# A change to a kernel

A Trainium2 kernel in Tile for eight cores. Each change is traced through the code before it is run; then its result is given, and at the end why.

## The inputs

From the reference program:

~~~python
kernel_name = 'mk_decoder_preln_d1_seqx_r4_c810b8'
~~~

The reference program's inputs, by name, type and shape, before any split over the cores:

~~~text
x: bfloat16 [4, 512, 512]
ctx_512: bfloat16 [4, 512, 128]
L0_attn_w_norm: bfloat16 [512]
L0_attn_W_in: bfloat16 [2576, 512]
L0_attn_w_conv: bfloat16 [1024, 1, 4]
L0_attn_dt_bias: bfloat16 [16]
L0_attn_A_log: bfloat16 [16]
L0_attn_W_h2i: bfloat16 [1024, 16]
L0_attn_W_out: bfloat16 [512, 1024]
L0_ffn_gate_w: bfloat16 [512, 16]
L0_ffn_expert_bias: bfloat16 [16]
L0_ffn_shared_gate_w: bfloat16 [512, 256]
L0_ffn_shared_up_w: bfloat16 [512, 256]
L0_ffn_shared_down_w: bfloat16 [256, 512]
L0_ffn_experts_gate_up: bfloat16 [16, 512, 512]
L0_ffn_experts_down: bfloat16 [16, 256, 512]
~~~

## The kernel

This version passes the check below. Parts that the changes do not touch are left out, as marked.

~~~python
import concourse.bass as bass
import concourse.tile as tile
from concourse import mybir
from concourse.dve_ops import TENSOR_MUL_SAT, TENSOR_SCALAR_MUL_SAT
from concourse.masks import make_identity
from concourse.replica_groups import get_cc_xor_peer_info
BF = mybir.dt.bfloat16
F32 = mybir.dt.float32
I32 = mybir.dt.int32
F16 = mybir.dt.float16
AF = mybir.ActivationFunctionType
OP = mybir.AluOpType
AX = mybir.AxisListType
GROUPS = [list(range(8))]
BIG = 3.0e38
LN_EPS = 1e-5
RMS_EPS = 1.1920929e-07
def input_shard_spec():
    return {
        "x": (("core_a", "core_b"), None, None),
        "ctx_512": (("core_a", "core_b"), None, None),
    }
def kernel(tc, ins, outs):
# ... lines 24 to 27 left out
    const = tc.alloc_tile_pool(name="const", bufs=1)
    def T(shape, dt, name):
        return const.tile(shape, dt, name=name)
    early = tc.alloc_tile_pool(name="early", bufs=1)
    def E(shape, dt, name):
        return early.tile(shape, dt, name=name)
# ... lines 34 to 80 left out
    gw = T([128, 4, 16], BF, "gw")
# ... lines 82 to 84 left out
    NE = 9
    GU = T([128, NE + 1, 4, 512], BF, "GU")
    DN = T([128, NE + 1, 2, 512], BF, "DN")
# ... lines 88 to 90 left out
    def load_experts(lo, hi):
        for e in range(lo, hi):
            nc.sync.dma_start(out=GU[:, e, :, :], in_=ins["L0_ffn_experts_gate_up"][e, :, :].rearrange("(k p) f -> p k f", p=128))
            nc.sync.dma_start(out=DN[:, e, :, :], in_=ins["L0_ffn_experts_down"][e, :, :].rearrange("(k p) d -> p k d", p=128))
# ... lines 95 to 97 left out
    identf = T([128, 128], F32, "identf")
    make_identity(nc, identf[:])
    ident = T([128, 128], BF, "ident")
# ... lines 101 to 110 left out
    ones = T([128, 128], BF, "ones")
    nc.vector.memset(ones[:], 1.0)
    ci = T([1, 40], I32, "ci")
    for i, v in ((32, 1), (33, 256), (34, 4), (35, 2), (36, 768), (37, 260)):
        nc.vector.memset(ci[:, i : i + 1], v)
    cmin = T([1, 32], F32, "cmin")
# ... lines 117 to 122 left out
    iot2 = T([128, 512], F16, "iot2")
    sgs = [T([128, 2, 260], BF, "sg%d" % i) for i in range(3)]
# ... lines 125 to 128 left out
    gwf = T([128, 4, 16], F32, "gwf")
# ... lines 130 to 175 left out
    KT = T([128, 4, 2, 512], BF, "KT")
    def evac(eng, out_ap, in_ap):
        if eng == "v":
            nc.vector.tensor_copy(out=out_ap, in_=in_ap)
        else:
            nc.scalar.copy(out=out_ap, in_=in_ap)
    ps1 = tc.alloc_tile_pool(name="ps1", bufs=1, space=bass.MemoryType.PSUM)
    def trp(shape, name="tr"):
        return ps1.tile(shape, BF, name=name, tag="tr", bufs=3)
    def mmp(shape, name="mm"):
        return ps1.tile(shape, F32, name=name, tag="mm", bufs=4)
# ... lines 187 to 221 left out
    pm = ps1.tile([128, 512], F32, name="pm", tag="pm", bufs=1)
    def xi(t):
        p = mmp([128, 512])
        for k in range(4):
            nc.tensor.matmul(p[:], lhsT=WxiT[:, k, t * 128 : (t + 1) * 128], rhs=xnT[:, k, :], start=(k == 0), stop=(k == 3))
        evac("v", xip[:, t, 4:516], p[:])
    def conv(t):
        pc = mmp([128, 512])
        for j in range(4):
            nc.tensor.matmul(pc[:], lhsT=diag[:, t * 4 + j, :], rhs=xip[:, t, 1 + j : 513 + j], start=(j == 0), stop=(j == 3))
        nc.scalar.activation(out=xs_i[:, t, :], in_=pc[:], func=AF.Silu)
    def mean(t):
        nc.tensor.matmul(pm[:], lhsT=selm[:, t, :, :].rearrange("p h n -> p (h n)"), rhs=xs_i[:, t, :], start=(t == 0), stop=(t == 3))
    def wz_T(q, eng):
        pt = trp([128, 4, 2, 128])
        for k in range(4):
            for r in range(2):
                nc.tensor.transpose(pt[:, k, r, :], Wz[:, 2 * q + r, k * 128 : (k + 1) * 128], ident[:])
        evac(eng, WzT[:, :, q * 256 : (q + 1) * 256].rearrange("p k (r c) -> p k r c", r=2), pt[:])
    zs = E([128, 8, 256], BF, "zs")
    def z_proj(q):
        p = mmp([128, 2, 256])
        for r in range(2):
            it = 2 * q + r
            for k in range(4):
                nc.tensor.matmul(
                    p[:, r, :], lhsT=WzT[:, k, it * 128 : (it + 1) * 128], rhs=xnT[:, k, bass.ds(s_pe * 256, 256)],
                    start=(k == 0), stop=(k == 3),
                )
        nc.scalar.activation(out=zs[:, 2 * q : 2 * q + 2, :], in_=p[:], func=AF.Silu)
    def wo_T(q, eng):
        pt = trp([128, 2, 4, 128])
        for r in range(2):
            it = 2 * q + r
            for t in range(4):
                nc.tensor.transpose(pt[:, r, t, :], Wo[:, t, it * 128 : (it + 1) * 128], ident[:])
        evac(eng, WoT[:, 2 * q : 2 * q + 2, :], pt[:].rearrange("p r t c -> p r (t c)"))
    def wh_T(hg, eng):
        pt = trp([8, 8, 128])
        for it in range(8):
            nc.tensor.transpose(pt[:, it, :], Wh[:, it, hg * 8 : (hg + 1) * 8], ident[:])
        evac(eng, WhT[:, hg, :], pt[:].rearrange("p t c -> p (t c)"))
# ... lines 264 to 279 left out
    nc.gpsimd.memset(ctxp[:, :, :, 16:32], 0.0)
    nc.gpsimd.memset(ctxp[:, :, :, 16:17], 1.0)
    nc.gpsimd.tensor_copy(out=ctxp[:, :, :, 0:16], in_=ctx[:].rearrange("p t (h d) -> p t h d", d=16))
    ksq = E([128, 4, 128], F32, "ksq")
    nc.gpsimd.tensor_tensor(out=ksq[:], in0=ctx[:], in1=ctx[:], op=OP.mult)
    x1 = T([128, 2, 512], F32, "x1")
    qp = T([128, 2, 2, 4, 4, 32], BF, "qp")
    V = T([128, 4, 8, 17], BF, "V")
    nc.gpsimd.tensor_copy(out=V[:], in_=ctxp[:, :, :, 0:17])
    nc.gpsimd.tensor_copy(out=gwf[:], in_=gw[:])
    nc.gpsimd.tensor_scalar(out=ebf[:], in0=ebias[:], scalar1=0.5, scalar2=None, op0=OP.add)
    nc.gpsimd.affine_select(
        out=tri[:], in_=ones[:], pattern=[[1, 128]], compare_op=OP.is_ge, fill=0.0, base=0, channel_multiplier=-1
    )
    nc.gpsimd.iota(iot1[:], pattern=[[1, 16]], base=0, channel_multiplier=0, allow_small_or_imprecise_dtypes=True)
    nc.gpsimd.iota(iot2[:], pattern=[[1, 512]], base=1, channel_multiplier=0, allow_small_or_imprecise_dtypes=True)
    for a in sgs:
        nc.gpsimd.memset(a[:], 0.0)
    onef = E([128, 128], F32, "onef")
    nc.gpsimd.memset(onef[:], 1.0)
# ... lines 300 to 328 left out
    py = mmp([8, 512])
# ... lines 330 to 383 left out
    def keys():
        pt = trp([128, 2, 4, 128])
        for j in range(2):
            for kt in range(4):
                nc.tensor.transpose(pt[:, j, kt, :], ctxp[:, kt, 4 * j : 4 * j + 4, :].rearrange("p h c -> p (h c)"), ident[:])
        for r in range(4):
            evac("a", KT[32 * r : 32 * r + 32, r, :, :], pt[32 * r : 32 * r + 32].rearrange("p j t c -> p j (t c)"))
# ... lines 391 to 394 left out
    def inv_std(rs, var, eps):
        nc.vector.tensor_scalar(out=rs, in0=var, scalar1=eps[0], scalar2=eps[1], op0=OP.mult, op1=OP.add)
        nc.gpsimd.tensor_tensor(out=rs, in0=rs, in1=nhalf[:, 0:1], op=OP.pow)
    def out_proj(t):
        po = mmp([128, 512])
        for it in range(8):
            nc.tensor.matmul(po[:], lhsT=gT[:, it, t * 128 : (t + 1) * 128], rhs=WoT[:, it, :], start=(it == 0), stop=(it == 7))
        nc.vector.tensor_tensor(out=x1[:, t, :], in0=po[:], in1=xres[:, t, :], op=OP.add)
    def queries(t):
        nc.vector.bn_stats(out=st1[:, t, :], in_=x1[:, t, :])
        nc.vector.bn_aggr(out=mv1[:, t, :], in_=st1[:, t, :])
        inv_std(rs1[:, t : t + 1], mv1[:, t, 1:2], (16.0, 16.0 * LN_EPS))
        for j in range(2):
            nc.vector.tensor_scalar(
                out=qp[:, t, j, :, :, 0:16].rearrange("p g r d -> p r g d"),
                in0=x1[:, t, j * 256 : (j + 1) * 256].rearrange("p (r g d) -> p r g d", r=4, g=4),
                scalar1=mv1[:, t, 0:1], scalar2=rs1[:, t : t + 1], op0=OP.subtract, op1=OP.mult,
            )
    def q_transposes(t, tp):
        for j in range(2):
            for g in range(4):
                nc.tensor.transpose(tp[:, j, g, :], qp[:, t, j, g, :, :].rearrange("p r c -> p (r c)"), ident[:])
        nc.vector.tensor_copy(out=qT[:, t, :, :, :], in_=tp[:])
# ... lines 418 to 425 left out
    on, k256, k4, k2, k768, k260 = nc.values_load_multi_w_load_instructions(
        ci[0:1, 32:38], engines=engs, min_val=1, max_val=768, skip_runtime_bounds_check_because="constants"
    )[1]
# ... lines 429 to 432 left out
    ps2 = tc.alloc_tile_pool(name="ps2", bufs=1, space=bass.MemoryType.PSUM, reuse_waits="tile")
    x2 = T([128, 2, 512], F32, "x2")
    pp = tc.alloc_tile_pool(name="pp", bufs=1, reuse_waits="tile")
    def L(shape, dt, name):
        return pp.tile(shape, dt, name=name)
    GU2 = L([128, 16 - NE, 4, 512], BF, "GU2")
    DN2 = L([128, 16 - NE, 2, 512], BF, "DN2")
    for e in range(NE, 16):
        nc.sync.dma_start(out=GU2[:, e - NE, :, :], in_=ins["L0_ffn_experts_gate_up"][e, :, :].rearrange("(k p) f -> p k f", p=128))
        nc.sync.dma_start(out=DN2[:, e - NE, :, :], in_=ins["L0_ffn_experts_down"][e, :, :].rearrange("(k p) d -> p k d", p=128))
    W = [(GU, DN, e) if e < NE else (GU2, DN2, e - NE) for e in range(16)]
    st2 = L([128, 2, 8, 6], F32, "st2")
    mv2 = L([128, 2, 2], F32, "mv2")
    rs2 = L([128, 2], F32, "rs2")
    rh2 = L([128, 2], F32, "rh2")
    x2T = L([128, 2, 4, 128], F32, "x2T")
    hb = L([128, 2, 4, 128], BF, "hb")
    hT = L([128, 4, 256], BF, "hT")
    sco = L([128, 2, 16], F32, "sco")
    cen = L([128, 2, 16], F32, "cen")
    lgt = L([128, 2, 16], F32, "lgt")
    bia = L([128, 2, 16], F32, "bia")
# ... lines 455 to 458 left out
    after = L([128, 2, 2, 16], F32, "after")
    sel = L([128, 2, 32], BF, "sel")
    comb = L([128, 2, 2, 16], F32, "comb")
    wsl = L([128, 2, 2], F32, "wsl")
    den = L([128, 2], F32, "den")
    def small(shape, name, dt=F32):
        return ps2.tile(shape, dt, name=name, tag="O", bufs=2)
    PTs, Os = {}, {}
    def scores(t, kv, gp):
        j, r = kv // 4, kv % 4
        S = ps2.tile([128, 4, 2, 128], F32, name="S", tag="S", bufs=3)
        for kt in range(4):
            nc.tensor.matmul(
                S[:, kt, :, :], lhsT=KT[:, r, j, kt * 128 : (kt + 1) * 128],
                rhs=qT[:, t, j, 2 * gp : 2 * gp + 2, :], start=True, stop=True,
            )
        PT = pp.tile([128, 4, 2, 128], BF, name="PT", tag="PT", bufs=3)
        nc.scalar.activation(out=PT[:], in_=S[:], func=AF.Exp)
        PTs[t, kv, gp] = PT
    def values(t, kv, gp):
        if gp == 0:
            Os[t, kv] = small([128, 4, 17], "O")
        O, PT = Os[t, kv], PTs.pop((t, kv, gp))
        for g in range(2):
            for kt in range(4):
                nc.tensor.matmul(
                    O[:, 2 * gp + g, :], lhsT=PT[:, kt, g, :], rhs=V[:, kt, kv, :], start=(kt == 0), stop=(kt == 3)
                )
        if gp == 0:
            return
        rd = pp.tile([128, 4, 1], F32, name="rd", tag="rd", bufs=2)
        nc.vector.reciprocal(out=rd[:], in_=O[:, :, 16:17])
        at = pp.tile([128, 4, 16], F32, name="at", tag="at", bufs=2)
        nc.vector.tensor_tensor(out=at[:], in0=O[:, :, 0:16], in1=rd[:].to_broadcast([128, 4, 16]), op=OP.mult)
        c = slice(kv * 64, (kv + 1) * 64)
        nc.vector.tensor_tensor(out=x2[:, t, c], in0=x1[:, t, c], in1=at[:].rearrange("p g d -> p (g d)"), op=OP.add)
        nc.vector.bn_stats(out=st2[:, t, kv, :], in_=x2[:, t, c])
        if kv % 2:
            k = kv // 2
            px = small([128, 144], "px")
            nc.tensor.transpose(px[:, 0:128], x2[:, t, k * 128 : (k + 1) * 128], identf[:])
            nc.vector.tensor_copy(out=x2T[:, t, k, :], in_=px[:, 0:128])
            pxs[t, k] = px
    pxs = {}
    def logits(t, k):
        plg = pxs.pop((t, k))[:, 128:144]
        nc.tensor.matmul(plg, lhsT=x2T[:, t, k, :], rhs=gwf[:, k, :], start=True, stop=True)
        if k == 0:
            nc.vector.tensor_copy(out=lgt[:, t, :], in_=plg)
        elif k < 3:
            nc.vector.tensor_tensor(out=lgt[:, t, :], in0=lgt[:, t, :], in1=plg, op=OP.add)
        return plg
    def route(t):
        nc.vector.bn_aggr(out=mv2[:, t, :], in_=st2[:, t, :, :].rearrange("p a b -> p (a b)"))
        inv_std(rs2[:, t : t + 1], mv2[:, t, 1:2], (1.0, LN_EPS))
        nc.gpsimd.tensor_scalar(out=rh2[:, t : t + 1], in0=rs2[:, t : t + 1], scalar1=-0.5, scalar2=None, op0=OP.mult)
        nc.vector.scalar_tensor_tensor(
            out=cen[:, t, :], in0=gcs[:], scalar=mv2[:, t, 0:1], in1=lgt[:, t, :], op0=OP.mult, op1=OP.subtract
        )
        plg = logits(t, 3)
        nc.vector.tensor_tensor(out=cen[:, t, :], in0=cen[:, t, :], in1=plg, op=OP.subtract)
        nc.scalar.activation(out=sco[:, t, :], in_=cen[:, t, :], func=AF.Tanh, scale=rh2[:, t : t + 1])
        nc.vector.scalar_tensor_tensor(
            out=bia[:, t, :], in0=sco[:, t, :], scalar=0.5, in1=ebf[:], op0=OP.mult, op1=OP.add
        )
        nc.vector.max(out=m8[:, t, :], in_=bia[:, t, :])
        nc.vector.max_index(out=i8[:, t, :], in_max=m8[:, t, :], in_values=bia[:, t, :])
        nc.vector.tensor_copy(out=i8f[:, t, 0:2], in_=i8[:, t, 0:2])
        nc.vector.tensor_tensor(
            out=oh[:, t, :, :], in0=iot1[:].unsqueeze(1).to_broadcast([128, 2, 16]),
            in1=i8f[:, t, 0:2].unsqueeze(2).to_broadcast([128, 2, 16]), op=OP.is_equal,
        )
        nc.vector.tensor_tensor(
            out=after[:, t, :, :], in0=iot1[:].unsqueeze(1).to_broadcast([128, 2, 16]),
            in1=i8f[:, t, 0:2].unsqueeze(2).to_broadcast([128, 2, 16]), op=OP.is_gt,
        )
        nc.vector.tensor_tensor(out=sel[:, t, 0:16], in0=oh[:, t, 0, :], in1=oh[:, t, 1, :], op=OP.add)
        nc.vector.tensor_tensor(out=sel[:, t, 16:32], in0=after[:, t, 0, :], in1=after[:, t, 1, :], op=OP.add)
    def hidden(t):
        nc.vector.tensor_scalar(
            out=hb[:, t, :, :], in0=x2[:, t, :].rearrange("p (k d) -> p k d", k=4), scalar1=mv2[:, t, 0:1],
            scalar2=rs2[:, t : t + 1], op0=OP.subtract, op1=OP.mult,
        )
        ph = small([128, 4, 128], "ph", BF)
        for k in range(4):
            nc.tensor.transpose(ph[:, k, :], hb[:, t, k, :], ident[:])
        if t:
            nc.scalar.copy(out=hT[:, :, t * 128 : (t + 1) * 128], in_=ph[:])
        else:
            nc.vector.tensor_copy(out=hT[:, :, t * 128 : (t + 1) * 128], in_=ph[:])
    def weights(t):
        nc.vector.tensor_scalar(out=sco[:, t, :], in0=sco[:, t, :], scalar1=0.5, scalar2=0.5, op0=OP.mult, op1=OP.add)
        nc.vector.tensor_tensor(
            out=comb[:, t, :, :], in0=oh[:, t, :, :], in1=sco[:, t, :].unsqueeze(1).to_broadcast([128, 2, 16]), op=OP.mult
        )
        nc.vector.tensor_reduce(out=wsl[:, t, :], in_=comb[:, t, :, :], axis=AX.X, op=OP.add)
        nc.vector.tensor_tensor(out=den[:, t : t + 1], in0=wsl[:, t, 0:1], in1=wsl[:, t, 1:2], op=OP.add)
        nc.vector.tensor_scalar(out=den[:, t : t + 1], in0=den[:, t : t + 1], scalar1=1e-20, scalar2=None, op0=OP.add)
        nc.vector.reciprocal(out=den[:, t : t + 1], in_=den[:, t : t + 1])
        nc.vector.tensor_scalar(out=wsl[:, t, :], in0=wsl[:, t, :], scalar1=den[:, t : t + 1], scalar2=None, op0=OP.mult)
    def guard(t):
        with tc.If(unsafe):
            for j in range(2):
                for g in range(4):
                    for r in range(4):
                        pS = ps2.tile([128, 512], F32, name="pS", tag="S", bufs=3)
                        nc.tensor.matmul(pS[:], lhsT=qT[:, t, j, g, :], rhs=KT[:, r, j, :], start=True, stop=True)
                        nc.vector.tensor_reduce(out=rmx[:, j, g, r : r + 1], in_=pS[:], axis=AX.X, op=OP.max)
            nc.vector.tensor_scalar(
                out=qp[:, t, :, :, :, 16].rearrange("p b c d -> p (b c) d"), in0=rmx[:].rearrange("p b c d -> p (b c) d"),
                scalar1=-1.0, scalar2=None, op0=OP.mult,
            )
            q_transposes(t, small([128, 2, 4, 128], "tq", BF))
    q_transposes(0, small([128, 2, 4, 128], "tq", BF))
    guard(0)
    queries(1)
    q_transposes(1, small([128, 2, 4, 128], "tq", BF))
    units = [(t, kv, gp) for t in range(2) for kv in range(8) for gp in range(2)]
    for i, unit in enumerate(units):
        scores(*unit)
        if i == 5:
            guard(1)
        if i:
            values(*units[i - 1])
        if i > 1:
            t, kv, gp = units[i - 2]
            if gp == 1 and kv % 2 and kv < 7:
                logits(t, kv // 2)
        if i >= 15:
            g, d, e = (W + [(GU, DN, NE)])[i - 15]
            nc.tensor.keepalive_nop([nc.tensor.lower_ap(g[:, e, 3, 508:512]), nc.tensor.lower_ap(d[:, e, 1, 508:512])])
        if i == 20:
            route(0)
            hidden(0)
            weights(0)
    values(*units[-1])
    route(1)
    hidden(1)
    ps2.release()
    ps3 = tc.alloc_tile_pool(name="ps3", bufs=1, space=bass.MemoryType.PSUM, reuse_waits="tile")
    def bank(tag, bufs, name, shape=(128, 4, 128), dt=F32):
        return ps3.tile(list(shape), dt, name=name, tag=tag, bufs=bufs)
    B = [ps3.tile([128, 2, 256], F32, name="B%d" % i, tag="B%d" % i, bufs=1) for i in range(6)]
    YY = ps3.tile([128, 4, 256], F32, name="YY", tag="YY", bufs=1)
    Bf = [b[:].rearrange("p a b -> p (a b)") for b in B]
    YYf = YY[:].rearrange("p a b -> p (a b)")
    xs2 = L([128, 4, 768], BF, "xs2")
    xg = [L([128, 4, 256], BF, "xg%d" % i) for i in range(3)]
    YT = L([128, 4, 768], BF, "YT")
    P = L([128, 2, 512], BF, "P")
    P1 = L([128, 2, 512], BF, "P1")
    PW = L([128, 2, 512], BF, "PW")
    PW1 = L([128, 2, 512], BF, "PW1")
    prod = L([128, 2, 2, 16], F32, "prod")
    pj = L([128, 2, 2], F32, "pj")
    Q = L([128, 2, 4, 128], BF, "Q")
    Yb = L([128, 4, 512], BF, "Yb")
    mine = L([128, 2, 512], BF, "mine")
    aS = L([128, 2, 256], BF, "aS")
    nc.gpsimd.memset(xs2[:, :, 512:514], 0.0)
    engs = [mybir.EngineType.PE, mybir.EngineType.DVE, mybir.EngineType.Activation]
    sp = [nc.tensor.shape_register(e) for e in range(16)]
    sa = [nc.scalar.shape_register(e) for e in range(32)]
    sv = [nc.vector.shape_register(e) for e in range(32)]
    aTs = [L([128, 2, 256], BF, "aT%d" % i) for i in range(3)]
    s_x, s_up, s_silu, s_mul, s_down, s_put, s_as, s_q, s_qe, s_yt, s_ye, s_yv, s_acc, s_mine = [
        tc.alloc_semaphore("s_" + n)
        for n in ("x", "up", "silu", "mul", "down", "put", "as", "q", "qe", "yt", "ye", "yv", "acc", "mine")
    ]
    def pattern(eng, regs, e, rows):
        eng.move_shape(regs, [[(on, cnt[e]), r, (on, on), (on, on)] for r in rows])
    def copy(out, in_):
        return nc.vector.custom_op(TENSOR_SCALAR_MUL_SAT, out=out, in0=in_, s0=1.0, s1=1.0, imm2=BIG)
    def fetch(e):
        r = sv[4 * (e % 4) : 4 * (e % 4) + 4]
        pattern(nc.vector, r, e, [(k768, k4), (k256, k4), (k260, k2), (k256, k2)])
        if e >= 3:
            nc.vector.wait_ge(s_up, e - 2)
        copy(xg[e % 3][:].shape_from_register(r[1]), xs2[:, :, bass.ds(off_v[e], 256)].shape_from_register(r[0])).then_inc(s_x, 1)
    def up(e):
        nc.tensor.wait_ge(s_x, e + 1)
        if e >= 3:
            nc.tensor.wait_ge(s_mul, e - 2)
        for m in range(4):
            for k in range(4):
                i = nc.tensor.matmul(
                    B[e % 3 * 2 + m // 2][:, m % 2, :].shape_from_register(sp[e]),
                    lhsT=W[e][0][:, W[e][2], k, m * 128 : (m + 1) * 128],
                    rhs=xg[e % 3][:, k, :].shape_from_register(sp[e]), start=(k == 0), stop=(k == 3),
                )
        i.then_inc(s_up, 1)
    def act(e):
        sg = sgs[e % 3][:, :, 0:256]
        pattern(nc.scalar, [sa[2 * e], sa[2 * e + 1]], e, [(k256, k2), (k260, k2)])
        nc.scalar.wait_ge(s_up, e + 1)
        nc.scalar.activation(
            out=sg.shape_from_register(sa[2 * e + 1]), in_=B[e % 3 * 2][:].shape_from_register(sa[2 * e]), func=AF.Silu
        ).then_inc(s_silu, 1)
    def mul(e):
        r = sv[4 * (e % 4) : 4 * (e % 4) + 4]
        nc.vector.wait_ge(s_silu, e + 1)
        if e >= 3:
            nc.vector.wait_ge(s_down, e - 2)
        nc.vector.custom_op(
            TENSOR_MUL_SAT, out=aTs[e % 3][:].shape_from_register(r[3]), in0=B[e % 3 * 2 + 1][:].shape_from_register(r[3]),
            in1=sgs[e % 3][:, :, 0:256].shape_from_register(r[2]), s0=BIG, s1=-BIG,
        ).then_inc(s_mul, 1)
    def halves(e):
        if e < 14:
            return [YY[:, m, :] for m in range(4)]
        return [B[2 * (e - 13) + m // 2][:, m % 2, :] for m in range(4)]
    def down(e):
        Y = halves(e)
        nc.tensor.wait_ge(s_mul, e + 1)
        if 0 < e < 14:
            nc.tensor.wait_ge(s_put, e)
        for m in range(4):
            for k in range(2):
                i = nc.tensor.matmul(
                    Y[m].shape_from_register(sp[e]), lhsT=W[e][1][:, W[e][2], k, m * 128 : (m + 1) * 128],
                    rhs=aTs[e % 3][:, k, :].shape_from_register(sp[e]), start=(k == 0), stop=(k == 1),
                )
        i.then_inc(s_down, 1)
    def place(e):
        r = sv[4 * (e % 4) : 4 * (e % 4) + 4]
        nc.vector.wait_ge(s_down, e + 1)
        if e < 14:
            copy(YT[:, :, bass.ds(off_v[e], 256)].shape_from_register(r[0]), YY[:].shape_from_register(r[1])).then_inc(s_put, 1)
            return
        if e == 14:
            for q in (14, 15):
                pattern(nc.vector, sv[16 + 2 * (q - 14) : 18 + 2 * (q - 14)], q, [(k768, k2), (k256, k2)])
        h = sv[16 + 2 * (e - 14) : 18 + 2 * (e - 14)]
        for a in range(2):
            i = copy(
                YT[:, 2 * a : 2 * a + 2, bass.ds(off_v[e], 256)].shape_from_register(h[0]),
                B[2 * (e - 13) + a][:].shape_from_register(h[1]),
            )
        i.then_inc(s_put, 1)
    with tc.manual_schedule(engines=set(engs)):
        pos = Bf[0][:, 0:32].rearrange("p (t e) -> p t e", t=2)
        cn = Bf[1][0:1, 0:32]
        for t in range(2):
            nc.tensor.matmul(cn, lhsT=ones[:, 0:1], rhs=sel[:, t, :], start=(t == 0), stop=(t == 1))
        for t in range(2):
            nc.tensor.matmul(pos[:, t, :], lhsT=tri[:], rhs=sel[:, t, 0:16], start=True, stop=False)
            if t:
                nc.tensor.matmul(pos[:, t, :], lhsT=ones[:], rhs=sel[:, 0, 0:16], start=False, stop=False)
            for t2 in range(2):
                nc.tensor.matmul(pos[:, t, :], lhsT=ones[:], rhs=sel[:, t2, 16:32], start=False, stop=(t2 == 1))
        nc.vector.tensor_tensor(out=ci[:, 0:32], in0=cn, in1=cmin[:], op=OP.max)
        nc.vector.tensor_tensor(out=prod[:], in0=oh[:], in1=pos.unsqueeze(2).to_broadcast([128, 2, 2, 16]), op=OP.mult)
        nc.vector.tensor_reduce(
            out=pj[:].rearrange("p t j -> p (t j)"), in_=prod[:].rearrange("p t j e -> p (t j) e"), axis=AX.X, op=OP.add
        )
        for t in range(2):
            nc.vector.tensor_scalar(out=P1[:, t, :], in0=iot2[:], scalar1=pj[:, t, 0:1], scalar2=None, op0=OP.is_equal)
            nc.vector.scalar_tensor_tensor(
                out=P[:, t, :], in0=iot2[:], scalar=pj[:, t, 1:2], in1=P1[:, t, :], op0=OP.is_equal, op1=OP.add
            )
        weights(1)
        for t in range(2):
            for j in range(2):
                nc.gpsimd.tensor_scalar(
                    out=(PW, PW1)[j][:, t, :], in0=iot2[:], scalar1=pj[:, t, j : j + 1], scalar2=wsl[:, t, j : j + 1],
                    op0=OP.is_equal, op1=OP.mult,
                )
            nc.gpsimd.tensor_tensor(out=PW[:, t, :], in0=PW[:, t, :], in1=PW1[:, t, :], op=OP.add)
        def shared(m):
            for k in range(4):
                nc.tensor.matmul(
                    YY[:, m, :], lhsT=GU[:, NE, k, m * 128 : (m + 1) * 128], rhs=hT[:, k, :], start=(k == 0), stop=(k == 3)
                )
        shared(0)
        shared(1)
        vals = nc.values_load_multi_w_load_instructions(
            ci[0:1, 0:32], engines=engs, min_val=0, max_val=512, skip_runtime_bounds_check_because="counts and offsets"
        )[1]
        cnt, off_v = vals[0:16], vals[16:32]
        for e in range(16):
            pattern(nc.tensor, [sp[e]], e, [(on, on)])
        sh = pp.tile([128, 2, 256], BF, name="sh", tag="sh", bufs=1)
        nc.scalar.activation(out=sh[:], in_=YY[:, 0:2, :], func=AF.Silu)
        shared(2)
        shared(3)
        for k in range(4):
            for t in range(2):
                nc.tensor.matmul(Bf[2 + k], lhsT=hb[:, t, k, :], rhs=P[:, t, :], start=(t == 0), stop=(t == 1))
            evac("va"[k % 2], xs2[:, k, 0:512], Bf[2 + k])
        done = {
            (s_as, 1): [],            (s_x, 16): [xs2], (s_up, 16): list(xg), (s_silu, 16): [], (s_mul, 16): list(sgs),
            (s_down, 16): aTs + [GU, DN, GU2, DN2], (s_put, 16): [YT], (s_q, 1): [PW], (s_qe, 1): [Q], (s_yt, 4): [],
            (s_ye, 2): [], (s_yv, 2): [Yb], (s_acc, 2): [], (s_mine, 2): B + [YY, mine, x2, aS, sh],
        }
        with tc.tile_critical(name="experts", done=done):
            for e in range(3):
                fetch(e)
            up(0)
            act(0)
            up(1)
            act(1)
            nc.vector.tensor_tensor(out=aS[:], in0=YY[:, 2:4, :], in1=sh[:], op=OP.mult).then_inc(s_as, 1)
            mul(0)
            mul(1)
            for e in range(16):
                if e + 2 < 16:
                    up(e + 2)
                if e == 0:
                    nc.tensor.wait_ge(s_as, 1)
                down(e)
                if e + 3 < 16:
                    fetch(e + 3)
                if e + 2 < 16:
                    act(e + 2)
                place(e)
                if e + 2 < 16:
                    mul(e + 2)
            qb = Bf[0].bitcast(BF).rearrange("p (t b s) -> p t b s", t=2, b=4)
            for t in range(2):
                for b in range(4):
                    i = nc.tensor.transpose(qb[:, t, b, :], PW[:, t, b * 128 : (b + 1) * 128], ident[:])
            i.then_inc(s_q, 1)
            nc.scalar.wait_ge(s_q, 1)
            nc.scalar.copy(out=Q[:], in_=qb).then_inc(s_qe, 1)
            nc.tensor.wait_ge(s_put, 14)
            acc = [YYf[:, t * 512 : t * 512 + 512] for t in range(2)]
            for t in range(2):
                for k in range(2):
                    nc.tensor.matmul(
                        acc[t], lhsT=aS[:, k, t * 128 : (t + 1) * 128], rhs=DN[:, NE, k, :], start=(k == 0), stop=False
                    )
            nc.tensor.wait_ge(s_put, 16)
            for b in range(4):
                yb = (Bf[1], Bf[2], Bf[3], Bf[4])[b].bitcast(BF).rearrange("p (k s) -> p k s", k=8)
                for k in range(4):
                    i = nc.tensor.transpose(yb[:, k, :], YT[:, k, b * 128 : (b + 1) * 128], ident[:])
                i.then_inc(s_yt, 1)
                eng = (nc.vector, nc.scalar)[b % 2]
                eng.wait_ge(s_yt, b + 1)
                ybf = yb[:, 0:4, :].rearrange("p k s -> p (k s)")
                if b % 2:
                    nc.scalar.copy(out=Yb[:, b, :], in_=ybf).then_inc(s_ye, 1)
                else:
                    nc.vector.tensor_copy(out=Yb[:, b, :], in_=ybf).then_inc(s_yv, 1)
            nc.tensor.wait_ge(s_qe, 1)
            for t in range(2):
                for b in range(4):
                    if not t:
                        nc.tensor.wait_ge((s_yv, s_ye)[b % 2], b // 2 + 1)
                    i = nc.tensor.matmul(acc[t], lhsT=Q[:, t, b, :], rhs=Yb[:, b, :], start=False, stop=(b == 3))
                i.then_inc(s_acc, 1)
                nc.vector.wait_ge(s_acc, t + 1)
                nc.vector.tensor_tensor(out=mine[:, t, :], in0=acc[t], in1=x2[:, t, :], op=OP.add).then_inc(s_mine, 1)
    every = L([128, 8, 1024], BF, "every")
    minef = mine[:].rearrange("p t d -> p (t d)")
    order = (1, 2, 4, 5, 6, 3, 7)
    with tc.collective(replica_groups=GROUPS, shared_outs=[every[:]], sems=7) as cc:
        for arm in tc.SwitchCoreId([mybir.EngineType.Pool]):
            me = arm.logical % 8
            if me:
# ... lines 819 to 822 left out
                )
            else:
                cc.wait_entry_barrier(synchronizes=[])
                for r in order:
                    back = get_cc_xor_peer_info(arm.logical + r, r, node_id_4=arm.node_id_4)
                    cc.wait_inc(cc.sems[r - 1], bin(back.peer_dma_mask).count("1"), acquire=[every[:, r, :]])
    of = out[:, :, :].rearrange("b s d -> (b s) d").rearrange("(r t p) d -> p r t d", r=8, t=2)
    with tc.If(pid_sp == 0):
        nc.sync.dma_start(out=of[:, 0, :, :], in_=mine[:])
        for r in order:
            nc.sync.dma_start(out=of[:, r, :, :], in_=every[:, r, :].rearrange("p (t d) -> p t d", t=2))
    ps3.release()
    pp.release()
    const.release()
~~~

## The check

Each version is built for the chip and then run in the instruction-level simulator with its race detector on. The run must end, and the outputs must be finite and agree with the reference within bounds. A version can fail by a data race, a semaphore race, a deadlock, NaN or inf, wrong values, a read of memory that it has not written, or a refusal by the build. The simulator fills memory that was never written with NaN and refuses most reads of bytes that still belong to an earlier tile. Tile gives a tile its slot at its first write; tiles of one tag take their slots in the order in which the code first writes them, while other ready work may be reordered; a deadlock over slots is found when the kernel is built. The race detector takes semaphore waits and drains, with what follows from them, as order. Queue order serves between TensorE's matmuls and transposes, except in the row-tile case below; on another engine it does not order a compute instruction's write after an earlier compute instruction's read, whatever the distance. It also counts as data races, when nothing orders them, two engines on one PSUM bank and 32-partition quadrant, reads included; two matmuls from different row tiles of one tiling mode into one bank and quadrant; and two Pool instructions in which different Q7 cores both read or both write the same 16 partitions, the cores being counted from each operand's start partition. A wait on an engine's compute instruction covers its earlier compute instructions. Most reads of SBUF or PSUM bytes last written under another tensor's name are refused, padding included.

## Change 1, to the kernel above

~~~diff
--- before.py
+++ after.py
@@ -286,7 +286,7 @@
     qp = T([128, 2, 2, 4, 4, 32], BF, "qp")
     V = T([128, 4, 8, 17], BF, "V")
     nc.gpsimd.tensor_copy(out=V[:], in_=ctxp[:, :, :, 0:17])
-    nc.gpsimd.tensor_copy(out=gwf[:], in_=gw[:])
+    nc.gpsimd.tensor_scalar(out=gwf[:], in0=gw[:], scalar1=0.5, scalar2=None, op0=OP.mult)
     nc.gpsimd.tensor_scalar(out=ebf[:], in0=ebias[:], scalar1=0.5, scalar2=None, op0=OP.add)
     nc.gpsimd.affine_select(
         out=tri[:], in_=ones[:], pattern=[[1, 128]], compare_op=OP.is_ge, fill=0.0, base=0, channel_multiplier=-1
@@ -444,7 +444,6 @@
     st2 = L([128, 2, 8, 6], F32, "st2")
     mv2 = L([128, 2, 2], F32, "mv2")
     rs2 = L([128, 2], F32, "rs2")
-    rh2 = L([128, 2], F32, "rh2")
     x2T = L([128, 2, 4, 128], F32, "x2T")
     hb = L([128, 2, 4, 128], BF, "hb")
     hT = L([128, 4, 256], BF, "hT")
@@ -477,8 +476,8 @@
         PTs[t, kv, gp] = PT
     def values(t, kv, gp):
         if gp == 0:
-            Os[t, kv] = small([128, 4, 17], "O")
-        O, PT = Os[t, kv], PTs.pop((t, kv, gp))
+            Os[t, kv] = small([128, 96], "O")
+        O, PT = Os[t, kv][:, 0:68].rearrange("p (g d) -> p g d", g=4), PTs.pop((t, kv, gp))
         for g in range(2):
             for kt in range(4):
                 nc.tensor.matmul(
@@ -493,31 +492,28 @@
         c = slice(kv * 64, (kv + 1) * 64)
         nc.vector.tensor_tensor(out=x2[:, t, c], in0=x1[:, t, c], in1=at[:].rearrange("p g d -> p (g d)"), op=OP.add)
         nc.vector.bn_stats(out=st2[:, t, kv, :], in_=x2[:, t, c])
-        if kv % 2:
-            k = kv // 2
-            px = small([128, 144], "px")
-            nc.tensor.transpose(px[:, 0:128], x2[:, t, k * 128 : (k + 1) * 128], identf[:])
-            nc.vector.tensor_copy(out=x2T[:, t, k, :], in_=px[:, 0:128])
-            pxs[t, k] = px
-    pxs = {}
-    def logits(t, k):
-        plg = pxs.pop((t, k))[:, 128:144]
+        if kv % 2 and (t, kv) != (1, 7):
+            flip(t, kv // 2, small([128, 128], "px"))
+    def flip(t, k, px):
+        nc.tensor.transpose(px[:], x2[:, t, k * 128 : (k + 1) * 128], identf[:])
+        nc.vector.tensor_copy(out=x2T[:, t, k, :], in_=px[:])
+    def logits(t, k, plg):
         nc.tensor.matmul(plg, lhsT=x2T[:, t, k, :], rhs=gwf[:, k, :], start=True, stop=True)
         if k == 0:
             nc.vector.tensor_copy(out=lgt[:, t, :], in_=plg)
         elif k < 3:
             nc.vector.tensor_tensor(out=lgt[:, t, :], in0=lgt[:, t, :], in1=plg, op=OP.add)
-        return plg
-    def route(t):
+        else:
+            nc.vector.tensor_tensor(out=cen[:, t, :], in0=plg, in1=cen[:, t, :], op=OP.subtract)
+    def stats(t):
         nc.vector.bn_aggr(out=mv2[:, t, :], in_=st2[:, t, :, :].rearrange("p a b -> p (a b)"))
         inv_std(rs2[:, t : t + 1], mv2[:, t, 1:2], (1.0, LN_EPS))
-        nc.gpsimd.tensor_scalar(out=rh2[:, t : t + 1], in0=rs2[:, t : t + 1], scalar1=-0.5, scalar2=None, op0=OP.mult)
         nc.vector.scalar_tensor_tensor(
             out=cen[:, t, :], in0=gcs[:], scalar=mv2[:, t, 0:1], in1=lgt[:, t, :], op0=OP.mult, op1=OP.subtract
         )
-        plg = logits(t, 3)
-        nc.vector.tensor_tensor(out=cen[:, t, :], in0=cen[:, t, :], in1=plg, op=OP.subtract)
-        nc.scalar.activation(out=sco[:, t, :], in_=cen[:, t, :], func=AF.Tanh, scale=rh2[:, t : t + 1])
+    def route(t, early=lambda: None):
+        nc.scalar.activation(out=sco[:, t, :], in_=cen[:, t, :], func=AF.Tanh, scale=rs2[:, t : t + 1])
+        early()
         nc.vector.scalar_tensor_tensor(
             out=bia[:, t, :], in0=sco[:, t, :], scalar=0.5, in1=ebf[:], op0=OP.mult, op1=OP.add
         )
@@ -534,18 +530,18 @@
         )
         nc.vector.tensor_tensor(out=sel[:, t, 0:16], in0=oh[:, t, 0, :], in1=oh[:, t, 1, :], op=OP.add)
         nc.vector.tensor_tensor(out=sel[:, t, 16:32], in0=after[:, t, 0, :], in1=after[:, t, 1, :], op=OP.add)
-    def hidden(t):
+    def normed(t):
         nc.vector.tensor_scalar(
             out=hb[:, t, :, :], in0=x2[:, t, :].rearrange("p (k d) -> p k d", k=4), scalar1=mv2[:, t, 0:1],
             scalar2=rs2[:, t : t + 1], op0=OP.subtract, op1=OP.mult,
         )
-        ph = small([128, 4, 128], "ph", BF)
+    def hidden(t, ph):
         for k in range(4):
             nc.tensor.transpose(ph[:, k, :], hb[:, t, k, :], ident[:])
         if t:
-            nc.scalar.copy(out=hT[:, :, t * 128 : (t + 1) * 128], in_=ph[:])
+            nc.scalar.copy(out=hT[:, :, t * 128 : (t + 1) * 128], in_=ph)
         else:
-            nc.vector.tensor_copy(out=hT[:, :, t * 128 : (t + 1) * 128], in_=ph[:])
+            nc.vector.tensor_copy(out=hT[:, :, t * 128 : (t + 1) * 128], in_=ph)
     def weights(t):
         nc.vector.tensor_scalar(out=sco[:, t, :], in0=sco[:, t, :], scalar1=0.5, scalar2=0.5, op0=OP.mult, op1=OP.add)
         nc.vector.tensor_tensor(
@@ -578,63 +574,60 @@
         scores(*unit)
         if i == 5:
             guard(1)
+        if i > 2:
+            t, kv, gp = units[i - 3]
+            if gp == 1 and kv % 2 and kv < 7:
+                logits(t, kv // 2, Os[t, kv + 1][:, 72:88])
         if i:
             values(*units[i - 1])
-        if i > 1:
-            t, kv, gp = units[i - 2]
-            if gp == 1 and kv % 2 and kv < 7:
-                logits(t, kv // 2)
-        if i >= 15:
-            g, d, e = (W + [(GU, DN, NE)])[i - 15]
-            nc.tensor.keepalive_nop([nc.tensor.lower_ap(g[:, e, 3, 508:512]), nc.tensor.lower_ap(d[:, e, 1, 508:512])])
         if i == 20:
+            stats(0)
+            logits(0, 3, small([128, 16], "plg")[:])
             route(0)
-            hidden(0)
+            normed(0)
+            hidden(0, small([128, 4, 128], "ph", BF)[:])
             weights(0)
     values(*units[-1])
-    route(1)
-    hidden(1)
     ps2.release()
     ps3 = tc.alloc_tile_pool(name="ps3", bufs=1, space=bass.MemoryType.PSUM, reuse_waits="tile")
-    def bank(tag, bufs, name, shape=(128, 4, 128), dt=F32):
-        return ps3.tile(list(shape), dt, name=name, tag=tag, bufs=bufs)
+    YY = ps3.tile([128, 4, 256], F32, name="YY", tag="YY", bufs=1)
     B = [ps3.tile([128, 2, 256], F32, name="B%d" % i, tag="B%d" % i, bufs=1) for i in range(6)]
-    YY = ps3.tile([128, 4, 256], F32, name="YY", tag="YY", bufs=1)
     Bf = [b[:].rearrange("p a b -> p (a b)") for b in B]
     YYf = YY[:].rearrange("p a b -> p (a b)")
     xs2 = L([128, 4, 768], BF, "xs2")
-    xg = [L([128, 4, 256], BF, "xg%d" % i) for i in range(3)]
+    xg = [L([128, 4, 256], BF, "xg%d" % i) for i in range(8)]
     YT = L([128, 4, 768], BF, "YT")
     P = L([128, 2, 512], BF, "P")
     P1 = L([128, 2, 512], BF, "P1")
     PW = L([128, 2, 512], BF, "PW")
-    PW1 = L([128, 2, 512], BF, "PW1")
     prod = L([128, 2, 2, 16], F32, "prod")
     pj = L([128, 2, 2], F32, "pj")
-    Q = L([128, 2, 4, 128], BF, "Q")
-    Yb = L([128, 4, 512], BF, "Yb")
-    mine = L([128, 2, 512], BF, "mine")
     aS = L([128, 2, 256], BF, "aS")
     nc.gpsimd.memset(xs2[:, :, 512:514], 0.0)
     engs = [mybir.EngineType.PE, mybir.EngineType.DVE, mybir.EngineType.Activation]
+    Q = xg[5][:].rearrange("p a b -> p (a b)").rearrange("p (t b s) -> p t b s", t=2, b=4)
+    Yb = [xg[b][:].rearrange("p a b -> p (a b)")[:, 0:512] for b in range(4)]
+    mine = xg[4][:].rearrange("p a b -> p (a b)").rearrange("p (t d) -> p t d", t=2)
     sp = [nc.tensor.shape_register(e) for e in range(16)]
     sa = [nc.scalar.shape_register(e) for e in range(32)]
     sv = [nc.vector.shape_register(e) for e in range(32)]
     aTs = [L([128, 2, 256], BF, "aT%d" % i) for i in range(3)]
-    s_x, s_up, s_silu, s_mul, s_down, s_put, s_as, s_q, s_qe, s_yt, s_ye, s_yv, s_acc, s_mine = [
+    s_x, s_up, s_silu, s_mul, s_down, s_put, s_q, s_qe, s_yt, s_ye, s_yv, s_acc, s_mine = [
         tc.alloc_semaphore("s_" + n)
-        for n in ("x", "up", "silu", "mul", "down", "put", "as", "q", "qe", "yt", "ye", "yv", "acc", "mine")
+        for n in ("x", "up", "silu", "mul", "down", "put", "q", "qe", "yt", "ye", "yv", "acc", "mine")
     ]
     def pattern(eng, regs, e, rows):
         eng.move_shape(regs, [[(on, cnt[e]), r, (on, on), (on, on)] for r in rows])
     def copy(out, in_):
         return nc.vector.custom_op(TENSOR_SCALAR_MUL_SAT, out=out, in0=in_, s0=1.0, s1=1.0, imm2=BIG)
     def fetch(e):
-        r = sv[4 * (e % 4) : 4 * (e % 4) + 4]
+        r = sv[4 * (e % 7) : 4 * (e % 7) + 4]
         pattern(nc.vector, r, e, [(k768, k4), (k256, k4), (k260, k2), (k256, k2)])
-        if e >= 3:
-            nc.vector.wait_ge(s_up, e - 2)
-        copy(xg[e % 3][:].shape_from_register(r[1]), xs2[:, :, bass.ds(off_v[e], 256)].shape_from_register(r[0])).then_inc(s_x, 1)
+        if e >= 8:
+            nc.vector.wait_ge(s_up, e - 7)
+        copy(xg[e % 8][:].shape_from_register(r[1]), xs2[:, :, bass.ds(off_v[e], 256)].shape_from_register(r[0])).then_inc(s_x, 1)
+    def up_bank(e):
+        return (4, 2, 0)[e % 3]
     def up(e):
         nc.tensor.wait_ge(s_x, e + 1)
         if e >= 3:
@@ -642,9 +635,9 @@
         for m in range(4):
             for k in range(4):
                 i = nc.tensor.matmul(
-                    B[e % 3 * 2 + m // 2][:, m % 2, :].shape_from_register(sp[e]),
+                    B[up_bank(e) + m // 2][:, m % 2, :].shape_from_register(sp[e]),
                     lhsT=W[e][0][:, W[e][2], k, m * 128 : (m + 1) * 128],
-                    rhs=xg[e % 3][:, k, :].shape_from_register(sp[e]), start=(k == 0), stop=(k == 3),
+                    rhs=xg[e % 8][:, k, :].shape_from_register(sp[e]), start=(k == 0), stop=(k == 3),
                 )
         i.then_inc(s_up, 1)
     def act(e):
@@ -652,21 +645,21 @@
         pattern(nc.scalar, [sa[2 * e], sa[2 * e + 1]], e, [(k256, k2), (k260, k2)])
         nc.scalar.wait_ge(s_up, e + 1)
         nc.scalar.activation(
-            out=sg.shape_from_register(sa[2 * e + 1]), in_=B[e % 3 * 2][:].shape_from_register(sa[2 * e]), func=AF.Silu
+            out=sg.shape_from_register(sa[2 * e + 1]), in_=B[up_bank(e)][:].shape_from_register(sa[2 * e]), func=AF.Silu
         ).then_inc(s_silu, 1)
     def mul(e):
-        r = sv[4 * (e % 4) : 4 * (e % 4) + 4]
+        r = sv[4 * (e % 7) : 4 * (e % 7) + 4]
         nc.vector.wait_ge(s_silu, e + 1)
         if e >= 3:
             nc.vector.wait_ge(s_down, e - 2)
         nc.vector.custom_op(
-            TENSOR_MUL_SAT, out=aTs[e % 3][:].shape_from_register(r[3]), in0=B[e % 3 * 2 + 1][:].shape_from_register(r[3]),
+            TENSOR_MUL_SAT, out=aTs[e % 3][:].shape_from_register(r[3]), in0=B[up_bank(e) + 1][:].shape_from_register(r[3]),
             in1=sgs[e % 3][:, :, 0:256].shape_from_register(r[2]), s0=BIG, s1=-BIG,
         ).then_inc(s_mul, 1)
     def halves(e):
         if e < 14:
             return [YY[:, m, :] for m in range(4)]
-        return [B[2 * (e - 13) + m // 2][:, m % 2, :] for m in range(4)]
+        return [B[up_bank(e - 1) + m // 2][:, m % 2, :] for m in range(4)]
     def down(e):
         Y = halves(e)
         nc.tensor.wait_ge(s_mul, e + 1)
@@ -680,116 +673,130 @@
                 )
         i.then_inc(s_down, 1)
     def place(e):
-        r = sv[4 * (e % 4) : 4 * (e % 4) + 4]
+        r = sv[4 * (e % 7) : 4 * (e % 7) + 4]
         nc.vector.wait_ge(s_down, e + 1)
         if e < 14:
             copy(YT[:, :, bass.ds(off_v[e], 256)].shape_from_register(r[0]), YY[:].shape_from_register(r[1])).then_inc(s_put, 1)
             return
         if e == 14:
             for q in (14, 15):
-                pattern(nc.vector, sv[16 + 2 * (q - 14) : 18 + 2 * (q - 14)], q, [(k768, k2), (k256, k2)])
-        h = sv[16 + 2 * (e - 14) : 18 + 2 * (e - 14)]
+                pattern(nc.vector, sv[28 + 2 * (q - 14) : 30 + 2 * (q - 14)], q, [(k768, k2), (k256, k2)])
+        h = sv[28 + 2 * (e - 14) : 30 + 2 * (e - 14)]
         for a in range(2):
             i = copy(
                 YT[:, 2 * a : 2 * a + 2, bass.ds(off_v[e], 256)].shape_from_register(h[0]),
-                B[2 * (e - 13) + a][:].shape_from_register(h[1]),
+                B[up_bank(e - 1) + a][:].shape_from_register(h[1]),
             )
         i.then_inc(s_put, 1)
+    sh = L([128, 2, 256], BF, "sh")
+    accS = x2T[:].rearrange("p t k c -> p t (k c)")
+    def shared(t, m):
+        for k in range(4):
+            nc.tensor.matmul(
+                YY[:, m, t * 128 : (t + 1) * 128], lhsT=GU[:, NE, k, m * 128 : (m + 1) * 128],
+                rhs=hT[:, k, t * 128 : (t + 1) * 128], start=(k == 0), stop=(k == 3),
+            )
     with tc.manual_schedule(engines=set(engs)):
+        stats(1)
+        flip(1, 3, B[0][:, 0, 0:128])
+        shared(0, 0)
+        shared(0, 1)
+        logits(1, 3, Bf[1][:, 0:16])
+        shared(0, 2)
+        shared(0, 3)
+        route(1, lambda: normed(1))
+        hidden(1, Bf[2][:, 0:256].bitcast(BF).rearrange("p (k c) -> p k c", k=4))
+        nc.scalar.activation(out=sh[:, 0, 0:1], in_=ident[:, 0:1], func=AF.Silu)
         pos = Bf[0][:, 0:32].rearrange("p (t e) -> p t e", t=2)
         cn = Bf[1][0:1, 0:32]
-        for t in range(2):
-            nc.tensor.matmul(cn, lhsT=ones[:, 0:1], rhs=sel[:, t, :], start=(t == 0), stop=(t == 1))
         for t in range(2):
             nc.tensor.matmul(pos[:, t, :], lhsT=tri[:], rhs=sel[:, t, 0:16], start=True, stop=False)
             if t:
                 nc.tensor.matmul(pos[:, t, :], lhsT=ones[:], rhs=sel[:, 0, 0:16], start=False, stop=False)
             for t2 in range(2):
                 nc.tensor.matmul(pos[:, t, :], lhsT=ones[:], rhs=sel[:, t2, 16:32], start=False, stop=(t2 == 1))
-        nc.vector.tensor_tensor(out=ci[:, 0:32], in0=cn, in1=cmin[:], op=OP.max)
+        for t in range(2):
+            nc.tensor.matmul(cn, lhsT=ones[:, 0:1], rhs=sel[:, t, :], start=(t == 0), stop=(t == 1))
         nc.vector.tensor_tensor(out=prod[:], in0=oh[:], in1=pos.unsqueeze(2).to_broadcast([128, 2, 2, 16]), op=OP.mult)
         nc.vector.tensor_reduce(
             out=pj[:].rearrange("p t j -> p (t j)"), in_=prod[:].rearrange("p t j e -> p (t j) e"), axis=AX.X, op=OP.add
         )
+        nc.vector.tensor_tensor(out=ci[:, 0:32], in0=cn, in1=cmin[:], op=OP.max)
         for t in range(2):
-            nc.vector.tensor_scalar(out=P1[:, t, :], in0=iot2[:], scalar1=pj[:, t, 0:1], scalar2=None, op0=OP.is_equal)
-            nc.vector.scalar_tensor_tensor(
-                out=P[:, t, :], in0=iot2[:], scalar=pj[:, t, 1:2], in1=P1[:, t, :], op0=OP.is_equal, op1=OP.add
-            )
+            for j in range(2):
+                nc.vector.tensor_scalar(
+                    out=(P, P1)[j][:, t, :], in0=iot2[:], scalar1=pj[:, t, j : j + 1], scalar2=None, op0=OP.is_equal
+                )
+            nc.vector.tensor_tensor(out=P[:, t, :], in0=P[:, t, :], in1=P1[:, t, :], op=OP.add)
+        nc.vector.tensor_tensor(out=aS[:], in0=YY[:, 2:4, :], in1=sh[:], op=OP.mult)
         weights(1)
         for t in range(2):
             for j in range(2):
                 nc.gpsimd.tensor_scalar(
-                    out=(PW, PW1)[j][:, t, :], in0=iot2[:], scalar1=pj[:, t, j : j + 1], scalar2=wsl[:, t, j : j + 1],
+                    out=(PW, P1)[j][:, t, :], in0=iot2[:], scalar1=pj[:, t, j : j + 1], scalar2=wsl[:, t, j : j + 1],
                     op0=OP.is_equal, op1=OP.mult,
                 )
-            nc.gpsimd.tensor_tensor(out=PW[:, t, :], in0=PW[:, t, :], in1=PW1[:, t, :], op=OP.add)
-        def shared(m):
-            for k in range(4):
-                nc.tensor.matmul(
-                    YY[:, m, :], lhsT=GU[:, NE, k, m * 128 : (m + 1) * 128], rhs=hT[:, k, :], start=(k == 0), stop=(k == 3)
-                )
-        shared(0)
-        shared(1)
+            nc.gpsimd.tensor_tensor(out=PW[:, t, :], in0=PW[:, t, :], in1=P1[:, t, :], op=OP.add)
+        for m in range(4):
+            shared(1, m)
+        nc.scalar.activation(out=sh[:], in_=YY[:, 0:2, :], func=AF.Silu)
         vals = nc.values_load_multi_w_load_instructions(
             ci[0:1, 0:32], engines=engs, min_val=0, max_val=512, skip_runtime_bounds_check_because="counts and offsets"
         )[1]
         cnt, off_v = vals[0:16], vals[16:32]
         for e in range(16):
             pattern(nc.tensor, [sp[e]], e, [(on, on)])
-        sh = pp.tile([128, 2, 256], BF, name="sh", tag="sh", bufs=1)
-        nc.scalar.activation(out=sh[:], in_=YY[:, 0:2, :], func=AF.Silu)
-        shared(2)
-        shared(3)
+        for t in range(2):
+            for k in range(4):
+                nc.tensor.matmul(Bf[2 + k], lhsT=hb[:, t, k, :], rhs=P[:, t, :], start=(t == 0), stop=(t == 1))
         for k in range(4):
-            for t in range(2):
-                nc.tensor.matmul(Bf[2 + k], lhsT=hb[:, t, k, :], rhs=P[:, t, :], start=(t == 0), stop=(t == 1))
             evac("va"[k % 2], xs2[:, k, 0:512], Bf[2 + k])
+        for t in range(2):
+            for k in range(2):
+                nc.tensor.matmul(
+                    Bf[t], lhsT=aS[:, k, t * 128 : (t + 1) * 128], rhs=DN[:, NE, k, :], start=(k == 0), stop=(k == 1)
+                )
+            nc.scalar.copy(out=accS[:, t, :], in_=Bf[t])
+            nc.gpsimd.tensor_tensor(out=x2[:, t, :], in0=x2[:, t, :], in1=accS[:, t, :], op=OP.add)
         done = {
-            (s_as, 1): [],            (s_x, 16): [xs2], (s_up, 16): list(xg), (s_silu, 16): [], (s_mul, 16): list(sgs),
-            (s_down, 16): aTs + [GU, DN, GU2, DN2], (s_put, 16): [YT], (s_q, 1): [PW], (s_qe, 1): [Q], (s_yt, 4): [],
-            (s_ye, 2): [], (s_yv, 2): [Yb], (s_acc, 2): [], (s_mine, 2): B + [YY, mine, x2, aS, sh],
+            (s_x, 16): [xs2], (s_up, 16): [], (s_silu, 16): [], (s_mul, 16): list(sgs),
+            (s_down, 16): aTs + [GU, DN, GU2, DN2], (s_put, 16): [YT], (s_q, 1): [PW, ident], (s_qe, 1): [], (s_yt, 4): [],
+            (s_ye, 2): [], (s_yv, 2): [], (s_acc, 2): [], (s_mine, 2): B + [YY, x2] + xg,
         }
         with tc.tile_critical(name="experts", done=done):
+            nc.tensor.keepalive_nop([nc.tensor.lower_ap(w[:]) for w in (GU, DN, GU2, DN2)])
             for e in range(3):
                 fetch(e)
             up(0)
             act(0)
             up(1)
             act(1)
-            nc.vector.tensor_tensor(out=aS[:], in0=YY[:, 2:4, :], in1=sh[:], op=OP.mult).then_inc(s_as, 1)
             mul(0)
+            fetch(3)
             mul(1)
             for e in range(16):
                 if e + 2 < 16:
                     up(e + 2)
-                if e == 0:
-                    nc.tensor.wait_ge(s_as, 1)
                 down(e)
-                if e + 3 < 16:
-                    fetch(e + 3)
+                if e + 4 < 16:
+                    fetch(e + 4)
                 if e + 2 < 16:
                     act(e + 2)
                 place(e)
                 if e + 2 < 16:
                     mul(e + 2)
-            qb = Bf[0].bitcast(BF).rearrange("p (t b s) -> p t b s", t=2, b=4)
+            qb = Bf[4].bitcast(BF).rearrange("p (t b s) -> p t b s", t=2, b=4)
             for t in range(2):
                 for b in range(4):
                     i = nc.tensor.transpose(qb[:, t, b, :], PW[:, t, b * 128 : (b + 1) * 128], ident[:])
             i.then_inc(s_q, 1)
             nc.scalar.wait_ge(s_q, 1)
-            nc.scalar.copy(out=Q[:], in_=qb).then_inc(s_qe, 1)
+            nc.scalar.copy(out=Q, in_=qb).then_inc(s_qe, 1)
             nc.tensor.wait_ge(s_put, 14)
             acc = [YYf[:, t * 512 : t * 512 + 512] for t in range(2)]
-            for t in range(2):
-                for k in range(2):
-                    nc.tensor.matmul(
-                        acc[t], lhsT=aS[:, k, t * 128 : (t + 1) * 128], rhs=DN[:, NE, k, :], start=(k == 0), stop=False
-                    )
             nc.tensor.wait_ge(s_put, 16)
             for b in range(4):
-                yb = (Bf[1], Bf[2], Bf[3], Bf[4])[b].bitcast(BF).rearrange("p (k s) -> p k s", k=8)
+                yb = (Bf[5], Bf[2], Bf[3], Bf[0])[b].bitcast(BF).rearrange("p (k s) -> p k s", k=8)
                 for k in range(4):
                     i = nc.tensor.transpose(yb[:, k, :], YT[:, k, b * 128 : (b + 1) * 128], ident[:])
                 i.then_inc(s_yt, 1)
@@ -797,20 +804,20 @@
                 eng.wait_ge(s_yt, b + 1)
                 ybf = yb[:, 0:4, :].rearrange("p k s -> p (k s)")
                 if b % 2:
-                    nc.scalar.copy(out=Yb[:, b, :], in_=ybf).then_inc(s_ye, 1)
+                    nc.scalar.copy(out=Yb[b], in_=ybf).then_inc(s_ye, 1)
                 else:
-                    nc.vector.tensor_copy(out=Yb[:, b, :], in_=ybf).then_inc(s_yv, 1)
+                    nc.vector.tensor_copy(out=Yb[b], in_=ybf).then_inc(s_yv, 1)
             nc.tensor.wait_ge(s_qe, 1)
             for t in range(2):
                 for b in range(4):
                     if not t:
                         nc.tensor.wait_ge((s_yv, s_ye)[b % 2], b // 2 + 1)
-                    i = nc.tensor.matmul(acc[t], lhsT=Q[:, t, b, :], rhs=Yb[:, b, :], start=False, stop=(b == 3))
+                    i = nc.tensor.matmul(acc[t], lhsT=Q[:, t, b, :], rhs=Yb[b], start=(b == 0), stop=(b == 3))
                 i.then_inc(s_acc, 1)
                 nc.vector.wait_ge(s_acc, t + 1)
                 nc.vector.tensor_tensor(out=mine[:, t, :], in0=acc[t], in1=x2[:, t, :], op=OP.add).then_inc(s_mine, 1)
     every = L([128, 8, 1024], BF, "every")
-    minef = mine[:].rearrange("p t d -> p (t d)")
+    minef = mine.rearrange("p t d -> p (t d)")
     order = (1, 2, 4, 5, 6, 3, 7)
     with tc.collective(replica_groups=GROUPS, shared_outs=[every[:]], sems=7) as cc:
         for arm in tc.SwitchCoreId([mybir.EngineType.Pool]):
@@ -828,7 +835,7 @@
                     cc.wait_inc(cc.sems[r - 1], bin(back.peer_dma_mask).count("1"), acquire=[every[:, r, :]])
     of = out[:, :, :].rearrange("b s d -> (b s) d").rearrange("(r t p) d -> p r t d", r=8, t=2)
     with tc.If(pid_sp == 0):
-        nc.sync.dma_start(out=of[:, 0, :, :], in_=mine[:])
+        nc.sync.dma_start(out=of[:, 0, :, :], in_=mine)
         for r in order:
             nc.sync.dma_start(out=of[:, r, :, :], in_=every[:, r, :].rearrange("p (t d) -> p t d", t=2))
     ps3.release()
~~~

### Trace

1. The diff, in order.
 - `gwf` becomes 0.5 times `gw`; `rh2` goes.
 - O tiles become [128, 96], with columns 0:68 for values and 72:88 for logits; `px` shrinks to 128 columns.
 - `flip`, `logits(t, k, plg)`, `stats`, `route(t, early)`, `normed` and `hidden(t, ph)` replace the old helpers, and `cen` changes sign.
 - The unit loop puts logits at lag 3. The keepalive nops go. Block 1's routing moves into the manual section.
 - `YY` is allocated before `B`. `xg` grows from 3 to 8 buffers. `Q`, `Yb` and `mine` become views of `xg`. `PW1` and `s_as` go.
 - `fetch` uses `e % 7` and `e % 8`; `up_bank` remaps the banks; the half registers sit at 28 to 31.
 - `sh`, `accS` and `shared(t, m)` are defined before the manual section, whose body is reordered, the `aS` product included. The shared expert's down product is added into `x2` early.
 - `done`, the tail banks, the `acc` start flag and the output DMA follow.

2. Sign and scale. `stats` gives cen = gcs·mean − lgt. `logits` at k = 3 gives plg − cen = lgt + plg − gcs·mean, and tanh is scaled by `rs2`. The old form was tanh(−0.5·rs·(gcs·mean − lgt − plg)). The two agree if `gcs` is halved as well, which means it must be built from `gwf`. The lines that write `gcs` are left out, so this stays undecided on the printed code.

3. Do logits find a live O tile? Unit n is (t, kv, gp) with n = 16t + 2kv + gp.
 - For n = 3, (0,1,1), logits run at i = 6 into `Os[0, 2]`, created by `values(units[4])` at i = 5.
 - For n = 11 they run at i = 14 into `Os[0, 6]`, created at i = 13.
 - For n = 27 they run at i = 30 into `Os[1, 6]`, created at i = 29.
 The logits matmul has start=True and clears the bank's written bits. The gp = 0 groups are already complete, and the gp = 1 groups open with their own start. Column 88 is within 96. At i = 20 `lgt[:, 0]` has k = 0, 1 and 2 (i = 6, 10, 14), and `flip(0, 3)` ran at i = 16. These places close.

4. Space. `xg` adds 5 × 2048 = 10240 bytes per partition. Removed are `Q` 2048, `Yb` 4096, `mine` 2048 and `PW1` 2048, also 10240. PSUM holds `YY` at 4096 bytes (two banks) plus six banks, eight in all. No growth.

5. Start of the manual section. `stats(1)` reads `st2[:, 1]`, complete after `values(*units[-1])`. `flip(1, 3, B[0][:, 0, 0:128])` writes the first 128 columns of B0. `shared(0, m)` for m = 0 to 3 writes only `YY[:, m, 0:128]`, because the output slice is `t * 128 : (t + 1) * 128` with t = 0. `logits(1, 3, Bf[1][:, 0:16])`, `route(1, ...)` and `hidden(1, ...)` follow. The 256 fp32 columns of `Bf[2]`, seen as BF, give 512 elements, which is 4 × 128. Then `nc.scalar.activation(out=sh[:, 0, 0:1], in_=ident[:, 0:1], func=AF.Silu)` writes one element of `sh` per partition, evidently to bring the Silu table in early.

6. Who has written the inputs of the moved product? The line is `nc.vector.tensor_tensor(out=aS[:], in0=YY[:, 2:4, :], in1=sh[:], op=OP.mult)`. It stands after the `P` loop and before `weights(1)`. In program order the writes before it are:
 - to `YY`: `shared(0, 0..3)`, columns 0:128 of each m;
 - to `sh`: element [0, 0] only, out of 2 × 256.
 The other writes come later: `for m in range(4): shared(1, m)` writes columns 128:256 after the `PW` block, and `nc.scalar.activation(out=sh[:], in_=YY[:, 0:2, :], func=AF.Silu)` comes after that.

7. Could dependency tracking still make the product wait for the later writes? Dependencies are recorded as instructions are traced, from each tile's access history. A read traced first becomes the earlier side of a write-after-read pair, so `shared(1, 2)`, `shared(1, 3)` and the Silu wait for the product. The product waits only for `shared(0, m)` and the one-element activation. The Vector engine is also in the manual set, so its queue keeps the written order. No line defers the product, and no second `aS` write follows. In the old code it sat in the critical section, after the full `sh` and all four `shared(m)`. This is a real fault on every schedule.

8. What do the early-read bytes hold? `YY[:, 2, 128:256]` and `YY[:, 3, 128:256]` lie in banks that `ps2` used: tag S took 3 × 2 = 6 banks and tag O took 2. S tiles were written in full, and a `ph` or `tq` tile fills an O bank (2048 bytes). Whichever banks `YY` has, those columns were last written under another tile's name. Of `sh`, 511 of 512 elements have never been written under that name; they are NaN fill or bytes of an earlier tile. The check refuses this read of bytes that belong to an earlier tile, so the run stops at this instruction rather than carrying finite values onward.

9. Expert loop. `fetch(8)` waits s_up ≥ 1, that is `up(0)`, the last reader of `xg[0]`; `fetch(15)` waits for 8, `up(7)`. Registers 4·(e % 7) reach 27, and the half patterns use 28 to 31. At e = 3 `fetch(7)` reuses the registers of expert 0, whose `place` is already issued. `up_bank` is 4, 2, 0. `down(14)` uses `up_bank(13)` = 2 and `down(15)` uses `up_bank(14)` = 0, both after s_mul of 15 and 16. Closed.

10. Tail. `qb` in B4 follows `down(15)`'s wait of s_mul ≥ 16, so expert 15 has left B4. `yb` uses B5, B2, B3 and B0 after s_put ≥ 16. `Q`, `Yb` and `mine` overlay `xg[5]`, `xg[0..3]` and `xg[4]`, whose last readers, `up(8)` to `up(13)`, precede s_put 16 through the silu and mul chain; for `Q`, s_q comes later on the same TensorE queue than `up(13)`. `acc` with start=(b == 0) fits the addition already made into `x2`. `accS` reuses `x2T` after `logits(1, 3)` read it. These close.

11. Weighing. The `gcs` question is unseen and would only shift values later. The `aS` product comes before both the expert section and the outputs, and its inputs are unwritten on every schedule. The `YY` columns certainly hold another tile's bytes, so the read is refused. The forecast is a read of memory not yet written for this tile.

Verdict before the run: it reads memory that it has not written, or goes out of bounds (chance of passing: 3 in 100).

### Result

The version read memory that it had not written, or went out of bounds.

~~~text
concourse.bass_interp.WorkerFailure: Worker process crashed during simulation: 1 (exit code 1), 2 (exit code 1), 3 (exit code 1), 4 (exit code 1), 5 (exit code 1), 6 (exit code 1), 7 (exit code 1), 8 (exit code 1)
Worker 1 raised RuntimeError: Attempt to read data for psum tensor YY_1656 (id: 170) accessed memory that's potentially conflicting with
- tr_646 (line 184, id: 42)
(The other workers' errors are in this exception's `raised`, and on stderr.)
~~~

## Trying a fix

Steps 6 and 7 found this: the product into `aS` reads `YY[:, 2:4, :]` before `shared(1, m)` writes its right halves, and the message names `YY_1656` over `tr_646`, a `trp` tile. Moving it below the full Silu also cures its read of `sh`.

~~~diff
--- before.py
+++ after.py
@@ -729,5 +729,4 @@
                 )
             nc.vector.tensor_tensor(out=P[:, t, :], in0=P[:, t, :], in1=P1[:, t, :], op=OP.add)
-        nc.vector.tensor_tensor(out=aS[:], in0=YY[:, 2:4, :], in1=sh[:], op=OP.mult)
         weights(1)
         for t in range(2):
@@ -741,4 +740,5 @@
             shared(1, m)
         nc.scalar.activation(out=sh[:], in_=YY[:, 0:2, :], func=AF.Silu)
+        nc.vector.tensor_tensor(out=aS[:], in0=YY[:, 2:4, :], in1=sh[:], op=OP.mult)
         vals = nc.values_load_multi_w_load_instructions(
             ci[0:1, 0:32], engines=engs, min_val=0, max_val=512, skip_runtime_bounds_check_because="counts and offsets"
~~~

The product now follows all eight `shared` calls and the full `sh`, and still precedes the matmuls that read `aS`. No tile is added. The Vector queue waits for Silu, which depends only on TensorE and Scalar work already queued, so no cycle arises. The risk is a fault hidden so far: `gcs` on unprinted lines must follow the halved `gwf`, and the remapped banks and `xg` views have not yet run to the end. Chance of passing: 86 in 100.

The patched version passed the check.

The pass confirms the cure: the product now follows the writers of all that it reads, on the simulator; the patched version was not run on a chip. Nothing of the change is lost but the product's place before the `PW` block. The forecast's "depends only on TensorE and Scalar work" is false: `hb` and `sel` come from Vector, though earlier on its queue, so no cycle forms. Its `gcs` remark rested on left-out lines. Putting the second `shared` block and the full Silu before the product would also serve.

## Why change 1 failed

In straight-line Tile code outside a critical section, a write traced later cannot feed a read traced earlier: it only waits for it. The deciding rule comes from the check's text: most reads of SBUF or PSUM bytes last written under another tensor's name are refused, and this Vector read is one of them. Before the change the product stood in the critical section, after all of `YY[:, 2:4, :]` and `sh` was written.

A chip would be harmed too: by the code, half of `YY[:, 2:4, :]` and nearly all of `sh` would be stale in `aS`, which feeds the shared expert's output. This is read from the code, not seen on a chip.

The trace in hindsight. The forecast was right, and steps 6 and 7 decided it. Step 1's "The keepalive nops go" holds only for the unit loop: the change adds one `keepalive_nop` over `GU`, `DN`, `GU2` and `DN2` at the head of the critical section. Step 8's guess at the earlier owner, "in banks that `ps2` used", is incomplete: the earlier tile has tag `tr`, from `ps1`. Its clause that a `ph` tile fills an O bank (2048 bytes) is false: `ph` is [128, 4, 128] in bf16, which is 1024 bytes per partition. Only a `tq` tile fills the bank, so a slot of tag O that no executed `tq` has used can still hold bytes of a `ps1` tile. Its "Whichever banks `YY` has, those columns were last written under another tile's name" holds. The `gcs` doubt of step 2 rested on left-out lines; the patched version keeps the halved `gwf` and its values agree with the reference, so sign and scale agree within the bounds. Its pass also fits the closings of steps 3, 9 and 10, whose lines the patch leaves untouched.

To carry over. When an instruction is moved earlier, or the writer of one of its operands is split or moved later, check that every part of each operand it reads is written earlier in program order.
